# A change to a kernel

A Trainium2 kernel in raw Bass. Each change is traced through the code before it is run; then its result is given, and at the end why.

## The inputs

From the reference program:

~~~python
kernel_name = 'mk_metaformer_d2_conv_nchw384_1a81e6'
~~~

The reference program's inputs, by name, type and shape:

~~~text
x: float32 [4, 384, 32, 32]
L0_conv_x_proj_weight: float32 [4, 44, 384]
L0_conv_dt_projs_weight: float32 [4, 384, 12]
L0_conv_dt_projs_bias: float32 [4, 384]
L0_conv_A_logs: float32 [1536, 16]
L0_conv_Ds: float32 [1536]
L0_conv_ln_weight: float32 [384]
L0_conv_ln_bias: float32 [384]
L0_ffn_c_fc_1: float32 [1536, 32]
L0_ffn_c_fc_2: float32 [1, 12]
L0_ffn_c_proj_1: float32 [32, 1536]
L0_ffn_c_proj_2: float32 [12, 1]
L1_conv_in_proj_w: float32 [1536, 384]
L1_conv_conv_w: float32 [768, 4]
L1_conv_conv_b: float32 [768]
L1_conv_x_proj_w: float32 [56, 768]
L1_conv_dt_proj_w: float32 [768, 24]
L1_conv_dt_proj_b: float32 [768]
L1_conv_A_log: float32 [768, 16]
L1_conv_D: float32 [768]
L1_conv_out_proj_w: float32 [384, 768]
L1_conv_ln_gamma: float32 [384]
L1_conv_ln_beta: float32 [384]
L1_ffn_gate_w: float32 [384, 4]
L1_ffn_gate_b: float32 [4]
L1_ffn_w1: float32 [4, 384, 1536]
L1_ffn_b1: float32 [4, 1536]
L1_ffn_w2: float32 [4, 1536, 384]
L1_ffn_b2: float32 [4, 384]
~~~

## The kernel

This version passes the check below. Parts that the changes do not touch are left out, as marked.

~~~python
from contextlib import ExitStack
import numpy as np
import concourse.bass as bass
import concourse.mybir as mybir
ALU = mybir.AluOpType
ACT = mybir.ActivationFunctionType
AX = mybir.AxisListType
# ... lines 8 to 14 stand in the diff
L = HH * WW
CT = C // P
HALF = 512
NH = L // HALF
N = 16
K0, R0 = 4, 12
DI, R1 = 768, 24
DT1 = DI // P
GROUPS1 = DT1 // CT
BC = 2 * N
TAPS = 4
FF, RANK = 1536, 32
FT = FF // P
KR = C // RANK
E, HID = 4, 1536
HT = HID // P
SLICE = 3
SLICES = HT // SLICE
TT = L // P
VEC = {}
# ... lines 35 to 38 left out
    VEC[_name] = (_at, _at + _n)
    _at += _n
VEC_N = _at
def cols(c):
    return slice(c * HALF, (c + 1) * HALF)
def over_tiles(ap, n=CT):
    return ap.unsqueeze(1).to_broadcast([ap.shape[0], n, ap.shape[1]])
class Named(dict):
    __getattr__ = dict.__getitem__
def tensors(nc, stack, table):
    return {name: stack.enter_context(nc.sbuf_tensor(name, shape, dt)) for name, shape, dt in table}
def semaphores(nc, stack, stage, *signals):
    named = {s: stack.enter_context(nc.semaphore(f"{stage}_{s}")) for s in signals}
    return Named(all=list(named.values()), **named)
class Program:
    def __init__(self, nc, io):
        self.nc, self.io = nc, io
        self.last = None
    def clear_last(self, eng, stage):
        if self.last is not None:
            for s in self.last.all:
                eng.sem_clear(s)
        self.last = stage
def load_half(eng, dst, x, c, loaded):
    eng.dma_start(dst[:, :, cols(c)], x[:, :, cols(c)]).then_inc(loaded[c], 16)
def load_weights(p, m, st, image):
    nc, io = p.nc, p.io
    with nc.Block() as block:
        @block.sync
        def _(eng):
            eng.dma_start(m.ident[:, :], io["ident"]).then_inc(st.small, 16)
            eng.dma_start(m.mean_mat[:, :], io["mean_mat"]).then_inc(st.small, 16)
            eng.dma_start(m.vec[:, :], io["vec"]).then_inc(st.small, 16)
            eng.dma_start(m.kmask[:, :, :], io["kmask"]).then_inc(st.small, 16)
            eng.dma_start(m.emask[0:2 * RANK, :], io["emask"]).then_inc(st.small, 16)
            eng.dma_start(m.c2p[0:2 * RANK, :], io["c2p"]).then_inc(st.small, 16)
            eng.dma_start(m.A0[:, :], io["A0"]).then_inc(st.alog, 16)
            eng.dma_start(m.A1[:, :], io["A1"]).then_inc(st.alog, 16)
# ... lines 77 to 87 stand in the diff
            eng.memset(m.eps5[:, :], 1e-5).then_inc(st.own, 1)
            eng.memset(m.eps6[:, :], 1e-6).then_inc(st.own, 1)
            eng.wait_ge(st.small, 16 * 6)
            for kt in range(CT):
                a = VEC["c2"][0] + kt
                eng.tensor_scalar(m.kin[:, kt, :], m.kmask[:, kt, :], m.vec[:, a:a + 1], None,
# ... lines 94 to 104 stand in the diff
            d = m.vec[:, VEC["D0"][0]:VEC["D0"][1]].rearrange("p (k t) -> p t k", t=CT)
            eng.tensor_reduce(m.Dsum[:, :], d, AX.X, ALU.add).then_inc(st.own, 1)
        @block.scalar
        def _(eng):
            eng.wait_ge(st.alog, 32)
            eng.activation(m.A0[:, :], m.A0[:, :], ACT.Exp).then_inc(st.exped, 1)
            eng.activation(m.A1[:, :], m.A1[:, :], ACT.Exp).then_inc(st.exped, 1)
def layer_norm(p, m, st, src, dst, sq, rstd, eps, loaded=None, fetch=None, aside=None, after=None,
               residual=None, ready=None):
    nc, ps = p.nc, m.ps
    if residual is not None:
        function, scale_at, bias_at = residual[0], VEC[residual[1]][0], VEC[residual[2]][0]
    with nc.Block() as block:
        @block.sync
        def _(eng):
            p.clear_last(eng, st)
            if fetch is not None:
                fetch(eng)
        @block.gpsimd
        def _(eng):
            if aside is not None:
                aside(eng)
        @block.tensor
        def _(eng):
            for c in range(NH):
                if loaded is not None:
                    eng.wait_ge(loaded[c], 16)
# ... lines 132 to 169 left out
        def _(eng):
# ... lines 171 to 180 left out
            if residual is not None and function is not None:
                for c in range(NH):
                    eng.wait_ge(st.normed, c + 1)
                    for k in range(CT):
                        w, b = scale_at + k, bias_at + k
                        eng.activation(dst[:, k, cols(c)], dst[:, k, cols(c)], function, bias=m.vec[:, b:b + 1],
                                       scale=m.vec[:, w:w + 1]).then_inc(st.scaled, 1)
def norms_ahead(p, m, st, images, tiles, normed, sq, rstd, eps):
    nc, ps = p.nc, m.ps
# ... lines 190 to 194 left out
        def _(eng):
            p.clear_last(eng, st)
            for i, x in enumerate(images):
                eng.dma_start(tiles[i], x).then_inc(st.loaded[i], 16)
            for i in range(len(images)):
                eng.wait_ge(st.normed, (i + 1) * NH)
                eng.dma_start(normed[i], tiles[i]).then_inc(st.stored, 16)
            eng.wait_ge(st.stored, 16 * len(images))
# ... lines 203 to 223 left out
        def _(eng):
            for j in range(HALVES + 1):
                if j < HALVES:
                    t, at = half(j)
                    eng.wait_ge(st.mean, j + 1)
                    for k in range(CT):
                        eng.tensor_tensor(t[:, k, at], t[:, k, at], ps[:, j % 4, :], ALU.subtract).then_inc(st.centred, 1)
                if j:
                    t, at = half(j - 1)
                    eng.wait_ge(st.rstd, j)
                    eng.tensor_tensor(t[:, :, at], t[:, :, at], over_tiles(rstd[:, cols((j - 1) % 2)]),
                                      ALU.mult).then_inc(st.normed, 1)
# ... lines 236 to 255 left out
def lane_scans(p, m, st, directions, lanes, rows, turn=None, load_ahead=None):
    nc, ps, low = p.nc, m.ps, m.low
    STEPS = len(lanes) * N
    SLOTS, DRIVES, PRODS, HELD, BRING = 2, 2, 2, 2, 4
# ... lines 260 to 503 left out
            def take(i):
                eng.wait_ge(st.summed, (i + 1) * N)
                if lanes[i].after:
                    eng.wait_ge(st.taken, lanes[i].after)
                lanes[i].take(eng, flat(0)).then_inc(st.taken, 1)
# ... lines 509 to 519 left out
def fused_scans(p, m, g, st, moved, directions, tiles, rows, guests, pattern, out, following=None, turn=None, load_ahead=None):
    nc, ps, low = p.nc, m.ps, m.low
    TILES = tiles
# ... lines 523 to 525 left out
    SLOTS, DRIVES, PRODS, HELD, BRING = 4, 3, 3, 3, 3
# ... lines 527 to 532 left out
    PER = HT
    UNITS = len(guests) * E * PER
    HRING, WRING = 4, 2
# ... lines 536 to 553 left out
        block = TILES * N
        full, at = s // (2 * block), min(s % (2 * block), block)
        both = full * block + at
# ... lines 557 to 559 left out
        at = 0 if reverse(s) else HALF - 1
# ... lines 561 to 606 left out
        before, b = places[place_of[what, k] - SLOTS]
# ... lines 608 to 831 left out
            def gelu(u):
                b = VEC["b1"][0] + u // PER % E * HT + u % PER
                eng.wait_ge(st.hidden, u - u % 2 + 2)
                if u >= HRING:
                    eng.wait_ge(st.down, u - HRING + 1)
                eng.activation(g.h[:, u % HRING, :], hidden(u), ACT.Gelu,
                               bias=m.vec[:, b:b + 1]).then_inc(st.gelu, 1)
# ... lines 839 to 937 left out
            def take(i):
                x, j, c = lane(i)
                eng.wait_ge(st.back, i + 1)
                if i >= TILES:
                    eng.wait_ge(st.taken, i - TILES + 1)
                x.take(eng, j, c, bank("sum", i)).then_inc(st.taken, 1)
# ... lines 944 to 976 left out
def routing(p, m, g, late, st):
    nc, ps = p.nc, m.ps
# ... lines 979 to 981 left out
    TILES = HALF // P
    with nc.Block() as block:
        @block.sync
        def _(eng):
            p.clear_last(eng, st)
# ... lines 987 to 1004 left out
        def _(eng):
            eng.wait_ge(st.step, 3)
            eng.activation(pr[:, :, :], pr[:, :, :], ACT.Exp).then_inc(st.exped, 1)
            for r in range(E * NH):
                e, c = r // NH, r % NH
                eng.wait_ge(st.rows, r + 1)
                eng.activation(g.row[:, e, cols(c)], ps[:, r % 4, :], ACT.Copy).then_inc(st.row_taken, 1)
        @block.gpsimd
        def _(eng):
            rest = slice(L - QUARTER, L)
            eng.tensor_copy(late.x[:, :, :], m.x[:, :, rest]).then_inc(st.aside, 1)
            eng.tensor_copy(late.un[:, :, :], g.un[:, :, rest]).then_inc(st.aside, 1)
            for e in range(E):
                eng.wait_ge(st.row_taken, (e + 1) * NH)
                eng.tensor_copy(late.row[:, e, :], g.row[:, e, rest]).then_inc(st.aside, 1)
        @block.vector
        def _(eng):
# ... lines 1022 to 1034 left out
            eng.wait_ge(st.exped, 1)
# ... lines 1036 to 1038 left out
            for e in range(E):
                first = True
                for o in range(E):
                    if o == e:
                        continue
                    dst = rank[:, :, e] if first else t1[:, :]
# ... lines 1045 to 1047 left out
                    first = False
# ... lines 1049 to 1053 left out
            then(eng.tensor_tensor(g.comb[:, :, :], pr[:, :, :], each(t2[:, :]), ALU.mult))
            for r in range(E * NH):
                e, c = r // NH, r % NH
                if e:
                    eng.wait_ge(st.rows, r - NH + 1)
                for t in range(TILES):
# ... lines 1060 to 1098 stand in the diff
                if s == 0:
# ... lines 1100 to 1223 stand in the diff
        @block.sync
        def _(eng):
            p.clear_last(eng, st)
            if following is not None:
                eng.wait_ge(st.gated, CT)
                eng.dma_start(u, following).then_inc(st.fetched, 16)
                eng.wait_ge(st.fetched, 16)
            if sent is not None:
                eng.wait_ge(sent, 16)
        @block.tensor
        def _(eng):
            for f in range(CT):
                for c in range(NH):
                    for k in range(DT1):
                        if f == 0 and c == 0:
                            eng.wait_ge(st.gated, k + 1)
                        mm = eng.matmul(ps[:, 2 * f + c, :], w_out[:, k, f * P:(f + 1) * P], z[:, k, cols(c)],
                                        start=k == 0, stop=k == DT1 - 1)
                mm.then_inc(st.product, 1)
        @block.vector
        def _(eng):
            for t in range(DT1):
                eng.tensor_tensor(z[:, t, :], z[:, t, :], y[:, t, :], ALU.mult).then_inc(st.gated, 1)
        @block.scalar
        def _(eng):
            for f in range(CT):
                eng.wait_ge(st.product, f + 1)
                eng.activation(out[:, f, :].rearrange("p (c n) -> p c n", c=NH), ps[:, 2 * f:2 * f + 2, :],
                               ACT.Copy).then_inc(st.copied, 1)
# ... lines 1253 to 1261 left out
    for raw, hi, lo in ((g.raw1, g.w1_hi, g.w1_lo), (g.raw2, g.w2_hi, g.w2_lo)):
# ... lines 1263 to 1282 left out
def experts(p, m, g, st, image, out):
    nc, ps = p.nc, m.ps
    UNITS = SLICE * NH
# ... lines 1286 to 1293 left out
        eng.matmul(out_ap, w_hi, x_hi, start=start, stop=False, skip_group_check=True)
        eng.matmul(out_ap, w_hi, x_lo, start=False, stop=False, skip_group_check=True)
        return eng.matmul(out_ap, w_lo, x_hi, start=False, stop=stop, skip_group_check=True)
    with nc.Block() as block:
        @block.sync
        def _(eng):
            p.clear_last(eng, st)
            for i in range(2, E * SLICES):
                eng.wait_ge(st.split, 2 * (i - 1))
                expert_slice(p, g, st, eng, i)
            for c in range(NH):
                eng.wait_ge(st.added, (E - 1) * CT * NH + (c + 1) * CT)
                eng.dma_start(out[:, :, cols(c)], g.tmp[:, c * CT:(c + 1) * CT, :]).then_inc(image.stored, 16)
        @block.gpsimd
        def _(eng):
            for i in range(1, E * SLICES):
                low_weights(g, st, eng, i)
        @block.scalar
        def _(eng):
            def gelu(i, v):
                e, s, u = i // SLICES, i % SLICES, i * UNITS + v
                t = s * SLICE + v // NH
                b = VEC["b1"][0] + e * HT + t
                eng.wait_ge(st.hidden, u + 1)
                if u >= RING:
                    eng.wait_ge(st.h_split, u - RING + 1)
                eng.activation(g.hid[:, u % RING, :], ps[:, 6 + u % 2, :], ACT.Gelu,
                               bias=m.vec[:, b:b + 1]).then_inc(st.gelu, 1)
            def high(i):
                slot = i % 2
                eng.wait_ge(st.got[slot], 32 * (i // 2 + 1))
                for raw, hi in ((g.raw1, g.w1_hi), (g.raw2, g.w2_hi)):
                    if i >= 2:
                        eng.wait_ge(st.down, (i - 1) * UNITS)
                        eng.wait_ge(st.split, 2 * (i - 1))
                    eng.activation(hi[:, slot, :, :], raw[:, slot, :, :], ACT.Copy).then_inc(st.high, 1)
# ... lines 1330 to 1340 left out
        def _(eng):
# ... lines 1342 to 1406 left out
            def accumulate(e, c):
                for f in range(CT):
# ... lines 1409 to 1412 left out
                    dst = m.x[:, f, cols(c)] if e < E - 1 else g.tmp[:, c * CT + f, :]
# ... lines 1414 to 1420 left out
            PER_EXPERT = SLICES * UNITS
            for u in range(ALL):
# ... lines 1423 to 1433 left out
                e, at = u // PER_EXPERT, u % PER_EXPERT
# ... lines 1435 to 1444 left out
        def _(eng):
# ... lines 1446 to 1453 left out
            def up(i, v):
# ... lines 1455 to 1471 left out
            def down(i, v):
# ... lines 1473 to 1482 left out
                mm.then_inc(st.down, 1)
# ... lines 1484 to 1497 left out
def build(nc, io, out, rows, half_rows, normed):
    with ExitStack() as ctx:
        p = Program(nc, io)
        banks = ctx.enter_context(nc.psum_tensor("banks", [P, 8, HALF], F32))
        resident = tensors(nc, ctx, [
                ("x", [P, CT, L], F32), ("vec", [P, VEC_N], F32), ("ident", [P, P], F32), ("mean_mat", [P, P], F32),
# ... lines 1504 to 1513 stand in the diff
        s_norm = [stage("norm_a", *ln), stage("norm_b", *ln)]
        s_scan = stage("scan", "projected", "ones", "low", "stored", "dt", "magnitude", "exped", "logged", "delta", "du",
                       "turned", "kept", "kept_held", "decay", "dbu", "scanned", "prod", "pooled", "summed", "copied",
                       "back", "taken", "loaded", "hidden", "gelu", "down", "evicted", "accumulated", "ahead",
                       "w1_0", "w1_1", "w2_0", "w2_1", *(f"b{i}" for i in range(4)), *(f"c{i}" for i in range(N // 2)))
        s_scan.b = [s_scan[f"b{i}"] for i in range(4)]
# ... lines 1520 to 1527 stand in the diff
                        *(f"loaded{i}" for i in range(B - 1)))
        s_ahead.loaded = [s_ahead[f"loaded{i}"] for i in range(B - 1)]
        s_moe = stage("moe", "ones", "got0", "got1", "scores", "step", "exped", "u_high", "u_split", "high", "split", "hidden", "gelu", "h_high", "h_split", "down",
                      "diag", "rows", "row_taken", "weighed", "added")
# ... lines 1532 to 1539 stand in the diff
            def _(eng):
                p.clear_last(eng, None)
        with ExitStack() as conv:
            m = Named(ps=banks, **resident, **tensors(nc, conv, [
                    ("h", [P, CT, L], F32),
                    ("prod", [P, CT, L], F32),
                    ("Bb", [P, 2, L], F32), ("Cb", [P, 2, L], F32),
                    ("big", [P, 4 * CT, L], F32)]))
            rstd = m.Cb[:, 0, :]
            u, ut, ys = m.big[:, 0:CT, :], m.big[:, CT:2 * CT, :], m.big[:, 2 * CT:3 * CT, :]
            un = m.big[:, 3 * CT:4 * CT, :]
            xin, z = m.big[:, 0:DT1, :], m.big[:, DT1:2 * DT1, :]
            def scan_tensors(stack, name):
                made = tensors(nc, stack, [
# ... lines 1554 to 1558 left out
            def first_image():
# ... lines 1560 to 1573 left out
                for d, (k, take) in enumerate(order):
                    src = ut if k % 2 else u
# ... lines 1576 to 1582 left out
                    lane_scans(p, scan_tensors(scans, "first"), s_scan, directions, lanes, rows, turn=(u, ut))
            def half_scan_tensors(stack, name):
                made = tensors(nc, stack, [
# ... lines 1586 to 1589 left out
                return Named(m, B=[m.Bb[:, 0, :], m.Bb[:, 1, :], m.Cb[:, 0, :]],
                             dBu=m.h[:, 0:2, :].rearrange("p a (b n) -> p (a b) n", n=HALF)[:, 0:3, :],
                             held=m.h[:, 1:3, :].rearrange("p a (b n) -> p (a b) n", n=HALF)[:, 1:4, :],
                             prods=m.prod[:, 0:2, :].rearrange("p a (b n) -> p (a b) n", n=HALF)[:, 0:3, :],
                             turned_sum=m.prod[:, 1, cols(1)], **named)
            def expert_tensors(stack, name):
                made = tensors(nc, stack, [(f"w1_{name}", [P, 2, CT, SLICE * P], F32), (f"w2_{name}", [P, 2, SLICE, C], F32)])
                named = {key[:-len(name) - 1]: t for key, t in made.items()}
# ... lines 1598 to 1632 stand in the diff
                    shared_scans(name, late, before, following)
                layer_norm(p, m, s_norm[0], m.h, m.h, m.prod, rstd, m.eps5, residual=(None, "gamma", "beta"))
            def whole_scans(name, following):
                with ExitStack() as scans:
                    ms = scan_tensors(scans, name + "_1")
# ... lines 1638 to 1647 left out
                    lane_scans(p, ms, s_scan, mamba, lanes, rows,
                               load_ahead=lambda eng, done: eng.dma_start(w_out, p.io["w_out"]).then_inc(done, 16))
# ... lines 1650 to 1678 left out
            def decay_0(k):
                def at(j, n):
# ... lines 1681 to 1683 left out
            def to_scans(name, g, late):
                layer_norm(p, m, s_norm[1], m.x, un, m.prod, rstd, m.eps5)
                with ExitStack() as route:
                    made = tensors(nc, route, [
# ... lines 1688 to 1717 left out
        with ExitStack() as moe:
# ... lines 1719 to 1731 left out
            layer_norm(p, m, s_norm[1], m.x, g.un, g.tmp[:, :, :].rearrange("p (k c) n -> p k (c n)", c=NH), g.row[:, 0, :], m.eps5,
                       fetch=lambda eng: [expert_slice(p, g, s_moe, eng, i) for i in range(2)],
# ... lines 1734 to 1738 left out
            def _(eng):
                eng.wait_ge(s_image.stored, 16 * NH)
                for s in s_image.all:
                    eng.sem_clear(s)
                p.clear_last(eng, None)
def kernel(**inputs):
# ... lines 1745 to 1755 left out
    vec = {
        "D0": a["L0_conv_Ds"].reshape(K0 * CT, P).T,
        "D1": a["L1_conv_D"].reshape(DT1, P).T,
        "conv_w": rows(a["L1_conv_conv_w"], DT1).reshape(P, -1), "conv_b": a["L1_conv_conv_b"].reshape(DT1, P).T,
        "ln_w": a["L0_conv_ln_weight"].reshape(CT, P).T, "ln_b": a["L0_conv_ln_bias"].reshape(CT, P).T,
        "gamma": a["L1_conv_ln_gamma"].reshape(CT, P).T, "beta": a["L1_conv_ln_beta"].reshape(CT, P).T,
# ... lines 1762 to 1766 left out
    block = np.arange(C)[:, None] // KR == np.arange(RANK)[None]
# ... lines 1768 to 1772 left out
        "kmask": rows(np.tile(block.astype(np.float32), (1, 3)), CT),
        "emask": np.tile(block.T.astype(np.float32), (2, 1)),
        "c2p": np.tile(a["L0_ffn_c_proj_2"][:, 0], (2 * RANK, RANK)),
# ... lines 1776 to 1781 left out
        "fc1": np.tile(a["L0_ffn_c_fc_1"].T, (3, 1)),
# ... lines 1783 to 1790 left out
    io = {n[:-3]: nc.dram_tensor(n, v.shape, mybir.dt.from_np(v.dtype), kind="ExternalInput").ap()
          for n, v in arrays.items()}
    out = nc.dram_tensor("out", (B, P, CT, L), F32, kind="ExternalOutput").ap()
    rows = nc.dram_tensor("rows", (2, BC, L), F32, kind="Internal").ap()
    half_rows = nc.dram_tensor("half_rows", (2, BC, HALF), F32, kind="Internal").ap()
    normed = nc.dram_tensor("normed", (B, P, CT, L), F32, kind="Internal").ap()
# ... lines 1797 to 1800 left out
~~~

## The check

Each version is built for the chip and then run in the instruction-level simulator with its race detector on. The run must end, and the outputs must be finite and agree with the reference within bounds. A version can fail by a data race, a semaphore race, a deadlock, NaN or inf, wrong values, a read of memory that it has not written, or a refusal by the build. The simulator fills memory that was never written with NaN and refuses most reads of bytes that still belong to an earlier tile.

## Change 1, to the kernel above

~~~diff
--- before.py
+++ after.py
@@ -8,7 +8,7 @@
 F32 = mybir.dt.float32
 F32R = mybir.dt.float32r
 BF16 = mybir.dt.bfloat16
-EXP_LN = "natural_log_exp_and_others"
+EXP_LN, GELU, SILU = "natural_log_exp_and_others", "gelu_and_others", "silu_and_others"
 P = 128
 QUARTER = 256
 B, C, HH, WW = 4, 384, 32, 32
@@ -77,11 +77,11 @@
             eng.dma_start(m.w0x[:, :, :, :], io["w0x"]).then_inc(st.big, 16)
             eng.dma_start(m.lowk[BC:BC + 1 + R0, 0:K0 * C], io["dtw0"]).then_inc(st.big, 16)
             eng.dma_start(m.lowk[BC:BC + 1 + R1, K0 * C:K0 * C + DI], io["dtw1"]).then_inc(st.big, 16)
-            eng.dma_start(m.fc2[:, :, :], io["proj1"]).then_inc(st.kron, 16)
+            eng.dma_start(m.proj1[:, :, :], io["proj1"]).then_inc(st.big, 16)
             eng.dma_start(m.w1x[:, :, :], io["w1x"]).then_inc(st.big, 16)
             for c in range(NH):
                 load_half(eng, m.x, io["x"][0], c, image.loaded)
-            eng.wait_ge(st.big, 16 * 4)
+            eng.wait_ge(st.big, 16 * 5)
             p.clear_last(eng, st)
         @block.vector
         def _(eng):
@@ -94,11 +94,6 @@
                                   ALU.mult).then_inc(st.own, 1)
             eng.tensor_tensor(m.kout[0:2 * RANK, :], m.emask[0:2 * RANK, :], m.c2p[0:2 * RANK, :],
                               ALU.mult).then_inc(st.own, 1)
-            eng.wait_ge(st.kron, 16)
-            eng.tensor_copy(m.proj1[:, :, 0:RANK], m.fc2[:, :, :]).then_inc(st.split, 1)
-            eng.wait_ge(st.split, 1)
-            eng.tensor_tensor(m.proj1[:, :, RANK:2 * RANK], m.fc2[:, :, :], m.proj1[:, :, 0:RANK].bitcast(F32),
-                              ALU.subtract).then_inc(st.own, 1)
             eng.wait_ge(st.exped, 2)
             eng.tensor_scalar(m.A0[:, :], m.A0[:, :], -1.0, None, ALU.mult).then_inc(st.own, 1)
             eng.tensor_scalar(m.A1[:, :], m.A1[:, :], -1.0, None, ALU.mult).then_inc(st.own, 1)
@@ -1060,39 +1055,71 @@
                     tile = c * TILES + t
                     eng.tensor_scalar(g.diag[:, tile, :], m.ident[:, :], g.comb[:, tile, e:e + 1], None,
                                       ALU.mult).then_inc(st.diag, 1)
-def kron_raw(m):
-    return m.big[:, 0:2, :].rearrange("p a n -> p (a n)")[0:3 * RANK, 0:FF]
-def kron_weights(m, st, eng):
-    raw, w_up = kron_raw(m), m.kron_up
-    eng.wait_ge(st.raw, 16)
-    eng.tensor_copy(w_up[0:3 * RANK, :], raw).then_inc(st.w_up, 1)
-    eng.wait_ge(st.w_up, 1)
-    eng.tensor_tensor(w_up[2 * RANK:3 * RANK, :], raw[2 * RANK:3 * RANK, :],
-                      w_up[2 * RANK:3 * RANK, :].bitcast(F32), ALU.subtract).then_inc(st.w_up, 1)
-def kron_ffn(p, m, st, u, w):
+def between_scans(p, m, st, t, ys, xin, z, x=None, moved=None):
     nc, ps = p.nc, m.ps
-    SLOTS = 4
-    HRING = 4
-    hid = m.prod[:, 0:2, :].rearrange("p a (b n) -> p (a b) n", n=HALF)
-    z, g, h_hi, h_lo, w_up = m.kron_z, m.Bb[:, 1, :], m.kron_h_hi, m.kron_h_lo, m.kron_up
+    FIRST, SECOND, THIRD = 0, 2, 4
+    MEAN, VAR = (0, 1, 4, 5, 6, 6), (2, 3, 6, 7, 5, 7)
+    UPS, HRING, XRING = (2, 3, 4), 4, 2
+    UNITS = NH * FT
+    OUTS = (2, 3, 4, 0, 1, 5)
+    PRODUCTS = 2 * DT1
+    EPS = (m.eps5, m.eps5, m.eps6)
+    rest = slice(L - 2 * QUARTER, L - QUARTER)
+    rstd, sq = m.Cb[:, 0, :], m.prod
+    g = m.Bb[:, 1, :]
+    h = [m.Bb[:, 0, cols(0)], m.Bb[:, 0, cols(1)], m.Cb[:, 1, cols(0)], m.Cb[:, 1, cols(1)]]
+    vec = m.vec
+    def norm_of(q):
+        return ((ys, ys), (m.x, m.h), (m.x, m.h))[q // NH]
+    def acc(f, c):
+        return m.prod[:, f % 3, cols(c)]
+    def out_bank(r):
+        return ps[:, OUTS[r % len(OUTS)], :]
     with nc.Block() as block:
         @block.sync
         def _(eng):
             p.clear_last(eng, st)
+            eng.dma_start(t.up_raw, p.io["fc1"]).then_inc(st.raw, 16)
+            eng.dma_start(t.w_raw, p.io["w_in"]).then_inc(st.loaded, 16)
+            if x is not None:
+                eng.wait_ge(moved.sent, 16 * (L // QUARTER - 1))
+                eng.dma_start(m.x[:, :, rest], x[:, :, rest]).then_inc(moved.reloaded, 16)
         @block.gpsimd
         def _(eng):
+            eng.memset(t.halo[:, 0, :, :], 0.0).then_inc(st.zeros, 1)
+            eng.wait_ge(st.raw, 16)
+            eng.tensor_copy(t.w_up[0:3 * RANK, :], t.up_raw).then_inc(st.w_up, 1)
+            eng.wait_ge(st.w_up, 1)
+            eng.tensor_tensor(t.w_up[2 * RANK:3 * RANK, :], t.up_raw[2 * RANK:3 * RANK, :],
+                              t.w_up[2 * RANK:3 * RANK, :].bitcast(F32), ALU.subtract).then_inc(st.w_up, 1)
+            eng.wait_ge(st.w_up, 2)
             eng.wait_ge(st.loaded, 16)
             for k in range(CT):
-                eng.tensor_copy(w.w_in_hi[:, k, :], w.raw[:, k, :]).then_inc(st.w_in, 1)
+                eng.tensor_copy(t.w_hi[:, k, :], t.w_raw[:, k, :]).then_inc(st.w_in, 1)
                 eng.wait_ge(st.w_in, 2 * k + 1)
-                eng.tensor_tensor(w.w_in_lo[:, k, :], w.raw[:, k, :], w.w_in_hi[:, k, :].bitcast(F32),
+                eng.tensor_tensor(t.w_lo[:, k, :], t.w_raw[:, k, :], t.w_hi[:, k, :].bitcast(F32),
                                   ALU.subtract).then_inc(st.w_in, 1)
-                eng.wait_ge(st.w_in, 2 * k + 2)
         @block.tensor
         def _(eng):
-            for c in range(NH):
+            def mean(q):
+                src, c = norm_of(q)[0], q % NH
+                if q // NH == 1:
+                    eng.wait_ge(st.added, c + 1)
+                if q // NH == 2:
+                    eng.wait_ge(st.widened, (c + 1) * CT)
                 for k in range(CT):
-                    mm = eng.matmul(ps[0:3 * RANK, c, :], m.kin[:, k, :], u[:, k, cols(c)], start=k == 0, stop=k == CT - 1)
+                    mm = eng.matmul(ps[:, MEAN[q], :], m.mean_mat[:, :], src[:, k, cols(c)], start=k == 0, stop=k == CT - 1)
+                mm.then_inc(st.mean, 1)
+            def variance(q):
+                for k in range(CT):
+                    eng.wait_ge(st.squared, q * CT + k + 1)
+                    mm = eng.matmul(ps[:, VAR[q], :], m.mean_mat[:, :], sq[:, k, cols(q % NH)], start=k == 0,
+                                    stop=k == CT - 1)
+                mm.then_inc(st.variance, 1)
+            def narrow(c):
+                eng.wait_ge(st.normed, SECOND + c + 1)
+                for k in range(CT):
+                    mm = eng.matmul(ps[0:3 * RANK, c, :], m.kin[:, k, :], m.h[:, k, cols(c)], start=k == 0, stop=k == CT - 1)
                 mm.then_inc(st.narrow, 1)
             def up(s):
                 c, f = s // FT, s % FT
@@ -1100,124 +1127,234 @@
                     eng.wait_ge(st.w_up, 2)
                 if f == 0:
                     eng.wait_ge(st.z, 2 * (c + 1))
-                if s >= SLOTS:
-                    eng.wait_ge(st.gelu, s - SLOTS + 1)
-                eng.matmul(ps[:, 2 + s % SLOTS, :], w_up[0:3 * RANK, f * P:(f + 1) * P],
-                           z[0:3 * RANK, cols(c)], start=True, stop=True).then_inc(st.up, 1)
+                if s >= len(UPS):
+                    eng.wait_ge(st.gelu, s - len(UPS) + 1)
+                eng.matmul(ps[:, UPS[s % len(UPS)], :], t.w_up[0:3 * RANK, f * P:(f + 1) * P], t.z[0:3 * RANK, cols(c)],
+                           start=True, stop=True).then_inc(st.up, 1)
             def down(s):
                 c, f = s // FT, s % FT
-                eng.wait_ge(st.split, s + 1)
-                eng.matmul(ps[0:2 * RANK, 6 + c, :], m.proj1[:, f, :], h_hi[:, s % HRING, :], start=f == 0, stop=False,
-                           skip_group_check=True)
-                eng.matmul(ps[0:2 * RANK, 6 + c, :], m.proj1[:, f, :], h_lo[:, s % HRING, :], start=False,
-                           stop=f == FT - 1, skip_group_check=True).then_inc(st.down, 1)
+                eng.wait_ge(st.gelu, s + 1)
+                eng.matmul(ps[0:RANK, 6 + c, :], m.proj1[:, f, :], h[s % HRING], start=f == 0, stop=f == FT - 1,
+                           skip_group_check=True).then_inc(st.down, 1)
             def widen(c):
                 eng.wait_ge(st.g, c + 1)
                 for k in range(CT):
                     s = c * CT + k
                     if s >= 2:
-                        eng.wait_ge(st.added, s - 1)
-                    eng.matmul(ps[:, s % 2, :], m.kout[0:2 * RANK, k * P:(k + 1) * P], g[0:2 * RANK, cols(c)],
+                        eng.wait_ge(st.widened, s - 1)
+                    eng.matmul(ps[:, s % 2, :], m.kout[0:RANK, k * P:(k + 1) * P], g[0:RANK, cols(c)],
                                start=True, stop=True).then_inc(st.wide, 1)
+            def product(c, f):
+                r = c * PRODUCTS + f
+                if f == 0:
+                    eng.wait_ge(st.split, c + 1)
+                if r == 0:
+                    eng.wait_ge(st.w_in, 2 * CT)
+                if r == 3:
+                    eng.wait_ge(st.widened, NH * CT)
+                if r >= len(OUTS):
+                    old = r - len(OUTS)
+                    eng.wait_ge(st.silu_z if old % 2 else st.first, old // 2 + 1)
+                at = (f // 2) * P + (DI if f % 2 else 0)
+                for k in range(CT):
+                    w_hi, w_lo = t.w_hi[:, k, at:at + P], t.w_lo[:, k, at:at + P]
+                    u_hi, u_lo = t.u_hi[:, k, cols(c)], t.u_lo[:, k, cols(c)]
+                    eng.matmul(out_bank(r), w_hi, u_hi, start=k == 0, stop=False, skip_group_check=True)
+                    eng.matmul(out_bank(r), w_hi, u_lo, start=False, stop=False, skip_group_check=True)
+                    mm = eng.matmul(out_bank(r), w_lo, u_hi, start=False, stop=k == CT - 1, skip_group_check=True)
+                mm.then_inc(st.product, 1)
+            mean(FIRST)
+            mean(FIRST + 1)
+            variance(FIRST)
+            variance(FIRST + 1)
+            mean(SECOND)
+            mean(SECOND + 1)
+            variance(SECOND)
+            variance(SECOND + 1)
+            narrow(0)
             up(0)
             up(1)
-            for s in range(NH * FT):
-                if s + 2 < NH * FT:
+            narrow(1)
+            for s in range(UNITS):
+                if s + 2 < UNITS:
                     up(s + 2)
                 down(s)
+                if s == FT + 1:
+                    widen(0)
+                if s == FT + 4:
+                    mean(THIRD)
+                if s == FT + 8:
+                    variance(THIRD)
+            widen(1)
             for c in range(NH):
-                widen(c)
+                for f in range(PRODUCTS):
+                    product(c, f)
+                    if c == 0 and f == 0:
+                        mean(THIRD + 1)
+                    if c == 0 and f == 2:
+                        variance(THIRD + 1)
         @block.scalar
         def _(eng):
-            for s in range(NH * FT):
+            eng.preload_act_table_set(EXP_LN)
+            def square(q):
+                dst, c = norm_of(q)[1], q % NH
+                for k in range(CT):
+                    eng.wait_ge(st.centred, q * CT + k + 1)
+                    eng.activation(sq[:, k, cols(c)], dst[:, k, cols(c)], ACT.Square).then_inc(st.squared, 1)
+            def inverse_root(q):
+                eng.wait_ge(st.variance, q + 1)
+                eng.activation(rstd[:, cols(q % NH)], ps[:, VAR[q], :], ACT.Ln,
+                               bias=EPS[q // NH][:, :]).then_inc(st.logged, 1)
+                eng.wait_ge(st.logged, q + 1)
+                eng.activation(rstd[:, cols(q % NH)], rstd[:, cols(q % NH)], ACT.Exp, scale=-0.5).then_inc(st.rstd, 1)
+            def scaled_gelu(c):
+                eng.wait_ge(st.normed, c + 1)
+                for k in range(CT):
+                    w, b = VEC["ln_w"][0] + k, VEC["ln_b"][0] + k
+                    eng.activation(ys[:, k, cols(c)], ys[:, k, cols(c)], ACT.Gelu, bias=vec[:, b:b + 1],
+                                   scale=vec[:, w:w + 1]).then_inc(st.scaled, 1)
+            def gelu(s):
                 eng.wait_ge(st.up, s + 1)
                 if s >= HRING:
-                    eng.wait_ge(st.split, s - HRING + 1)
-                eng.activation(hid[:, s % HRING, :], ps[:, 2 + s % SLOTS, :], ACT.Gelu).then_inc(st.whole, 1)
-                if s >= HRING:
                     eng.wait_ge(st.down, s - HRING + 1)
-                eng.activation(h_hi[:, s % HRING, :], ps[:, 2 + s % SLOTS, :], ACT.Gelu).then_inc(st.gelu, 1)
+                eng.activation(h[s % HRING], ps[:, UPS[s % len(UPS)], :], ACT.Gelu).then_inc(st.gelu, 1)
+            def high(c):
+                eng.wait_ge(st.normed, THIRD + c + 1)
+                eng.activation(t.u_hi[:, :, cols(c)], m.h[:, :, cols(c)], ACT.Copy).then_inc(st.high, 1)
+            def take(c, f):
+                n, r = c * DT1 + f, c * PRODUCTS + 2 * f
+                at, b = VEC["conv_w"][0] + f * TAPS + TAPS - 1, VEC["conv_b"][0] + f
+                eng.wait_ge(st.product, r + 1)
+                if n >= XRING:
+                    eng.wait_ge(st.tap, (n - XRING + 1) * (TAPS - 1))
+                eng.activation(t.xs[:, n % XRING, TAPS - 1:], out_bank(r), ACT.Copy).then_inc(st.copied, 1)
+                if c:
+                    eng.wait_ge(st.halo, f + 1)
+                else:
+                    eng.wait_ge(st.zeros, 1)
+                    eng.activation(t.halo[:, 1, f, :], out_bank(r)[:, HALF - TAPS + 1:], ACT.Copy).then_inc(st.halo, 1)
+                eng.activation(t.xs[:, n % XRING, 0:TAPS - 1], t.halo[:, c, f, :], ACT.Copy).then_inc(st.copied, 1)
+                if n >= 3:
+                    eng.wait_ge(st.silu_x, n - 2)
+                eng.activation(acc(f, c), out_bank(r), ACT.Identity, bias=vec[:, b:b + 1],
+                               scale=vec[:, at:at + 1]).then_inc(st.first, 1)
+            def gate(c, f):
+                r = c * PRODUCTS + 2 * f + 1
+                eng.wait_ge(st.product, r + 1)
+                eng.activation(z[:, f, cols(c)], out_bank(r), ACT.Silu).then_inc(st.silu_z, 1)
+            def silu_x(c, f):
+                n = c * DT1 + f
+                eng.wait_ge(st.tap, (n + 1) * (TAPS - 1))
+                eng.activation(xin[:, f, cols(c)], acc(f, c), ACT.Silu).then_inc(st.silu_x, 1)
+            square(FIRST)
+            square(FIRST + 1)
+            inverse_root(FIRST)
+            inverse_root(FIRST + 1)
+            eng.preload_act_table_set(GELU)
+            scaled_gelu(0)
+            scaled_gelu(1)
+            eng.preload_act_table_set(EXP_LN)
+            square(SECOND)
+            square(SECOND + 1)
+            inverse_root(SECOND)
+            inverse_root(SECOND + 1)
+            eng.preload_act_table_set(GELU)
+            for s in range(UNITS):
+                gelu(s)
+                if s == FT + 6:
+                    square(THIRD)
+                if s == FT + 9:
+                    eng.preload_act_table_set(EXP_LN)
+                    inverse_root(THIRD)
+                    eng.preload_act_table_set(GELU)
+            eng.preload_act_table_set(EXP_LN)
+            high(0)
+            square(THIRD + 1)
+            inverse_root(THIRD + 1)
+            eng.preload_act_table_set(SILU)
+            for n in range(NH * DT1):
+                c, f = n // DT1, n % DT1
+                if n == 1:
+                    high(1)
+                take(c, f)
+                gate(c, f)
+                if n:
+                    silu_x((n - 1) // DT1, (n - 1) % DT1)
+            silu_x(NH - 1, DT1 - 1)
         @block.vector
         def _(eng):
-            for c in range(NH):
+            def centre(q):
+                (src, dst), c = norm_of(q), q % NH
+                eng.wait_ge(st.mean, q + 1)
+                for k in range(CT):
+                    eng.tensor_tensor(dst[:, k, cols(c)], src[:, k, cols(c)], ps[:, MEAN[q], :],
+                                      ALU.subtract).then_inc(st.centred, 1)
+            def normalize(q):
+                dst, c = norm_of(q)[1], q % NH
+                eng.wait_ge(st.rstd, q + 1)
+                eng.wait_ge(st.centred, (q + 1) * CT)
+                eng.tensor_tensor(dst[:, :, cols(c)], dst[:, :, cols(c)], over_tiles(rstd[:, cols(c)]),
+                                  ALU.mult).then_inc(st.normed, 1)
+            def residual(c):
+                eng.wait_ge(st.scaled, (c + 1) * CT)
+                if x is not None:
+                    eng.wait_ge(moved.reloaded, 16 * (L // QUARTER))
+                eng.tensor_tensor(m.x[:, :, cols(c)], m.x[:, :, cols(c)], ys[:, :, cols(c)], ALU.add).then_inc(st.added, 1)
+            def take_narrow(c):
                 eng.wait_ge(st.narrow, c + 1)
-                eng.tensor_copy(z[0:3 * RANK, cols(c)], ps[0:3 * RANK, c, :]).then_inc(st.z, 1)
+                eng.tensor_copy(t.z[0:3 * RANK, cols(c)], ps[0:3 * RANK, c, :]).then_inc(st.z, 1)
                 eng.wait_ge(st.z, 2 * c + 1)
-                eng.tensor_tensor(z[RANK:2 * RANK, cols(c)], ps[RANK:2 * RANK, c, :],
-                                  z[RANK:2 * RANK, cols(c)].bitcast(F32), ALU.subtract).then_inc(st.z, 1)
-            for s in range(NH * FT):
-                eng.wait_ge(st.gelu, s + 1)
-                eng.wait_ge(st.whole, s + 1)
-                if s >= HRING:
-                    eng.wait_ge(st.down, s - HRING + 1)
-                eng.tensor_tensor(h_lo[:, s % HRING, :], hid[:, s % HRING, :], h_hi[:, s % HRING, :].bitcast(F32),
-                                  ALU.subtract).then_inc(st.split, 1)
-            for c in range(NH):
+                eng.tensor_tensor(t.z[RANK:2 * RANK, cols(c)], ps[RANK:2 * RANK, c, :],
+                                  t.z[RANK:2 * RANK, cols(c)].bitcast(F32), ALU.subtract).then_inc(st.z, 1)
+            def take_down(c):
                 eng.wait_ge(st.down, (c + 1) * FT)
-                eng.tensor_copy(g[0:2 * RANK, cols(c)], ps[0:2 * RANK, 6 + c, :]).then_inc(st.g, 1)
-            for c in range(NH):
+                eng.tensor_copy(g[0:RANK, cols(c)], ps[0:RANK, 6 + c, :]).then_inc(st.g, 1)
+            def add_wide(c):
                 for k in range(CT):
                     s = c * CT + k
                     eng.wait_ge(st.wide, s + 1)
-                    eng.tensor_tensor(m.x[:, k, cols(c)], m.x[:, k, cols(c)], ps[:, s % 2, :], ALU.add).then_inc(st.added, 1)
-def in_projection(p, m, st, w, u, xin, z):
-    nc, ps = p.nc, m.ps
-    SETS = 4
-    acc = m.prod
-    with nc.Block() as block:
-        @block.sync
-        def _(eng):
-            p.clear_last(eng, st)
-        @block.tensor
-        def _(eng):
-            for f in range(2 * DT1):
-                if f >= SETS:
-                    t = (f - SETS) // 2
-                    eng.wait_ge(st.silu_z if f % 2 else st.tap, t + 1 if f % 2 else TAPS * (t + 1))
-                at = (f // 2) * P + (DI if f % 2 else 0)
-                for c in range(NH):
-                    if f == 0:
-                        eng.wait_ge(st.split, c + 1)
-                    for k in range(CT):
-                        out_ap = ps[:, 2 * (f % SETS) + c, :]
-                        w_hi, w_lo = w.w_in_hi[:, k, at:at + P], w.w_in_lo[:, k, at:at + P]
-                        u_hi, u_lo = w.u_in_hi[:, k, cols(c)], w.u_in_lo[:, k, cols(c)]
-                        eng.matmul(out_ap, w_hi, u_hi, start=k == 0, stop=False, skip_group_check=True)
-                        eng.matmul(out_ap, w_hi, u_lo, start=False, stop=False, skip_group_check=True)
-                        mm = eng.matmul(out_ap, w_lo, u_hi, start=False, stop=k == CT - 1, skip_group_check=True)
-                mm.then_inc(st.product, 1)
-        @block.vector
-        def _(eng):
-            for c in range(NH):
+                    eng.tensor_tensor(m.x[:, k, cols(c)], m.x[:, k, cols(c)], ps[:, s % 2, :],
+                                      ALU.add).then_inc(st.widened, 1)
+            def low(c):
                 eng.wait_ge(st.high, c + 1)
-                eng.tensor_tensor(w.u_in_lo[:, :, cols(c)], u[:, :, cols(c)], w.u_in_hi[:, :, cols(c)].bitcast(F32),
+                eng.tensor_tensor(t.u_lo[:, :, cols(c)], m.h[:, :, cols(c)], t.u_hi[:, :, cols(c)].bitcast(F32),
                                   ALU.subtract).then_inc(st.split, 1)
-            for t in range(DT1):
-                f = 2 * t
-                x = ps[:, 2 * (f % SETS):2 * (f % SETS) + 2, :].rearrange("p c n -> p (c n)")
-                a = acc[:, t % 3, :]
-                at, b = VEC["conv_w"][0] + t * TAPS, VEC["conv_b"][0] + t
-                eng.wait_ge(st.product, f + 1)
-                if t >= 3:
-                    eng.wait_ge(st.silu_x, t - 2)
-                eng.tensor_scalar(a, x, m.vec[:, at + TAPS - 1:at + TAPS], m.vec[:, b:b + 1], ALU.mult,
-                                  ALU.add).then_inc(st.tap, 1)
+            def taps(c, f):
+                n, a = c * DT1 + f, acc(f, c)
+                eng.wait_ge(st.copied, 2 * (n + 1))
+                eng.wait_ge(st.first, n + 1)
                 for s in range(1, TAPS):
-                    eng.wait_ge(st.tap, TAPS * t + s)
-                    i = eng.scalar_tensor_tensor(out=a[:, s:L], in0=x[:, 0:L - s], scalar=m.vec[:, at + TAPS - 1 - s:at + TAPS - s],
-                                                 in1=a[:, s:L], op0=ALU.mult, op1=ALU.add)
-                    i.then_inc(st.tap, 1)
-        @block.scalar
-        def _(eng):
-            for c in range(NH):
-                eng.activation(w.u_in_hi[:, :, cols(c)], u[:, :, cols(c)], ACT.Copy).then_inc(st.high, 1)
-            for t in range(DT1):
-                f = 2 * t + 1
-                eng.wait_ge(st.product, f + 1)
-                eng.activation(z[:, t, :].rearrange("p (c n) -> p c n", c=NH), ps[:, 2 * (f % SETS):2 * (f % SETS) + 2, :],
-                               ACT.Silu).then_inc(st.silu_z, 1)
-                eng.wait_ge(st.tap, TAPS * (t + 1))
-                eng.activation(xin[:, t, :], acc[:, t % 3, :], ACT.Silu).then_inc(st.silu_x, 1)
+                    at = VEC["conv_w"][0] + f * TAPS + TAPS - 1 - s
+                    if s > 1:
+                        eng.wait_ge(st.tap, n * (TAPS - 1) + s - 1)
+                    eng.scalar_tensor_tensor(out=a, in0=t.xs[:, n % XRING, TAPS - 1 - s:TAPS - 1 - s + HALF],
+                                             scalar=vec[:, at:at + 1], in1=a, op0=ALU.mult,
+                                             op1=ALU.add).then_inc(st.tap, 1)
+            centre(FIRST)
+            centre(FIRST + 1)
+            normalize(FIRST)
+            normalize(FIRST + 1)
+            residual(0)
+            residual(1)
+            centre(SECOND)
+            centre(SECOND + 1)
+            normalize(SECOND)
+            normalize(SECOND + 1)
+            take_narrow(0)
+            take_narrow(1)
+            take_down(0)
+            add_wide(0)
+            centre(THIRD)
+            normalize(THIRD)
+            take_down(1)
+            low(0)
+            add_wide(1)
+            centre(THIRD + 1)
+            normalize(THIRD + 1)
+            for n in range(NH * DT1):
+                taps(n // DT1, n % DT1)
+                if n == 0:
+                    low(1)
 def out_projection(p, m, st, w_out, y, z, out, sent=None, following=None, u=None):
     nc, ps = p.nc, m.ps
     with nc.Block() as block:
@@ -1504,10 +1641,10 @@
                 ("eps5", [P, 1], F32), ("eps6", [P, 1], F32), ("Dsum", [P, CT], F32),
                 ("kin", [P, CT, 3 * RANK], F32), ("kout", [P, C], F32), ("A0", [P, K0 * N * CT], F32),
                 ("A1", [P, N * DT1], F32), ("w0x", [P, K0, CT, BC + R0], F32), ("lowk", [P, K0 * C + DI], F32),
-                ("proj1", [P, FT, 2 * RANK], F32R), ("w1x", [P, DT1, BC + R1], F32)])
+                ("proj1", [P, FT, RANK], F32), ("w1x", [P, DT1, BC + R1], F32)])
         def stage(name, *signals):
             return semaphores(nc, ctx, name, *signals)
-        s_load = stage("load", "small", "alog", "kron", "big", "split", "own", "exped")
+        s_load = stage("load", "small", "alog", "big", "own", "exped")
         ln = ("fetched", "mean", "centred", "squared", "variance", "logged", "rstd", "normed", "scaled", "added")
         s_image = stage("image", "stored", "loaded0", "loaded1")
         s_image.loaded = (s_image.loaded0, s_image.loaded1)
@@ -1520,8 +1657,9 @@
         s_scan.c = [s_scan[f"c{i}"] for i in range(N // 2)]
         s_scan.w1, s_scan.w2 = (s_scan.w1_0, s_scan.w1_1), (s_scan.w2_0, s_scan.w2_1)
         s_route = stage("route", "aside", "ones", "scores", "step", "exped", "diag", "rows", "row_taken")
-        s_ffn = stage("ffn", "loaded", "w_in", "raw", "w_up", "narrow", "z", "up", "whole", "gelu", "split", "down", "g", "wide", "added")
-        s_xz = stage("xz", "high", "split", "product", "tap", "silu_z", "silu_x")
+        s_mid = stage("mid", "mean", "centred", "squared", "variance", "logged", "rstd", "normed", "scaled", "added", "raw", "w_up",
+                      "loaded", "w_in", "narrow", "z", "up", "gelu", "down", "g", "wide", "widened", "high", "split",
+                      "product", "copied", "first", "tap", "halo", "zeros", "silu_z", "silu_x")
         s_out = stage("out", "gated", "product", "copied", "fetched")
         s_moved = stage("moved", "sent", "reloaded")
         s_ahead = stage("ahead", "mean", "centred", "squared", "variance", "logged", "rstd", "normed", "stored",
@@ -1532,8 +1670,7 @@
         s_moe.got = [s_moe.got0, s_moe.got1]
         with ExitStack() as once:
             m = Named(ps=banks, **resident, **tensors(nc, once, [
-                ("kmask", [P, CT, 3 * RANK], F32), ("emask", [P, C], F32), ("c2p", [P, C], F32),
-                    ("fc2", [P, FT, RANK], F32)]))
+                ("kmask", [P, CT, 3 * RANK], F32), ("emask", [P, C], F32), ("c2p", [P, C], F32)]))
             load_weights(p, m, s_load, s_image)
         with nc.Block() as block:
             @block.sync
@@ -1598,35 +1735,19 @@
                 return Named(h=m.Cb[:, 1, :].rearrange("p (r n) -> p r n", r=4),
                              tmp=m.prod[:, 2, 0:CT * QUARTER].rearrange("p (f n) -> p f n", f=CT), **named)
             def from_scans(name, late=None, before=None, x=None, following=None):
-                rest = slice(L - 2 * QUARTER, L - QUARTER)
-                def last_chunk(eng):
-                    eng.wait_ge(s_moved.sent, 16 * (L // QUARTER - 1))
-                    eng.dma_start(m.x[:, :, rest], x[:, :, rest]).then_inc(s_moved.reloaded, 16)
-                layer_norm(p, m, s_norm[0], ys, ys, m.prod, rstd, m.eps5, residual=(ACT.Gelu, "ln_w", "ln_b"),
-                           fetch=None if x is None else last_chunk,
-                           ready=None if x is None else (s_moved.reloaded, 16 * (L // QUARTER)))
+                raw = m.big[:, 0:DT1, :].rearrange("p a n -> p (a n)")
+                with ExitStack() as wide:
+                    made = tensors(nc, wide, [
+                        ("w_hi_" + name, [P, CT, 2 * DI], F32R), ("w_lo_" + name, [P, CT, 2 * DI], F32R),
+                        ("u_hi_" + name, [P, CT, L], F32R), ("u_lo_" + name, [P, CT, L], F32R),
+                        ("z_" + name, [P, L], F32R), ("w_up_" + name, [P, FF], F32R),
+                        ("xs_" + name, [P, 2, HALF + TAPS - 1], F32), ("halo_" + name, [P, 2, DT1, TAPS - 1], F32)])
+                    t = Named(w_raw=raw[:, 0:CT * 2 * DI].rearrange("p (k n) -> p k n", k=CT),
+                              up_raw=raw[0:3 * RANK, CT * 2 * DI:CT * 2 * DI + FF],
+                              **{key[:-len(name) - 1]: made[key] for key in made})
+                    between_scans(p, m, s_mid, t, ys, xin, z, x, s_moved)
                 if x is not None:
-                    p.last = Named(all=s_norm[0].all + s_moved.all)
-                w_raw = m.big[:, DT1:2 * DT1, :].rearrange("p a n -> p (a n)")[:, 0:CT * 2 * DI]
-                w_raw = w_raw.rearrange("p (k n) -> p k n", k=CT)
-                with ExitStack() as wide:
-                    w = Named(raw=w_raw, **{key: t for key, t in zip(("w_in_hi", "w_in_lo"), tensors(nc, wide, [
-                        ("w_in_hi" + name, [P, CT, 2 * DI], F32R), ("w_in_lo" + name, [P, CT, 2 * DI], F32R)]).values())})
-                    with ExitStack() as kron:
-                        made = tensors(nc, kron, [
-                            ("kron_z" + name, [P, L], F32R), ("kron_h_hi" + name, [P, 4, HALF], F32R),
-                            ("kron_h_lo" + name, [P, 4, HALF], F32R), ("kron_up" + name, [P, FF], F32R)])
-                        mk = Named(m, **{key[:-len(name)]: t for key, t in made.items()})
-                        def fetch(eng):
-                            eng.dma_start(kron_raw(m), io["fc1"]).then_inc(s_ffn.raw, 16)
-                            eng.dma_start(w.raw, io["w_in"]).then_inc(s_ffn.loaded, 16)
-                        layer_norm(p, m, s_norm[1], m.x, m.h, m.prod, rstd, m.eps5, fetch=fetch,
-                                   aside=lambda eng: kron_weights(mk, s_ffn, eng))
-                        kron_ffn(p, mk, s_ffn, m.h, w)
-                    made = tensors(nc, wide, [("u_in_hi" + name, [P, CT, L], F32R), ("u_in_lo" + name, [P, CT, L], F32R)])
-                    w = Named(w, **{key[:-len(name)]: t for key, t in made.items()})
-                    layer_norm(p, m, s_norm[0], m.x, m.h, m.prod, rstd, m.eps6)
-                    in_projection(p, m, s_xz, w, m.h, xin, z)
+                    p.last = Named(all=s_mid.all + s_moved.all)
                 if before is None:
                     whole_scans(name, following)
                 else:
~~~

### Trace

1. Hunks in order.
 - Header: adds the names `GELU` and `SILU`.
 - `load_weights`: `proj1` is loaded directly on `st.big`, whose wait becomes 16 * 5; the fc2 split is gone.
 - `kron_*` and `in_projection` are replaced by one block, `between_scans`. It uses all 8 PSUM banks, `prod`, `h`, `Bb`, `Cb`, `big`, `m.x` and tile group `t`.
 - Residents: `proj1` becomes [P, FT, RANK] F32. `s_load` loses two signals; `s_mid` (31) replaces `s_ffn` (15) and `s_xz` (6). `fc2` goes.
 - `from_scans` allocates `w_hi, w_lo, u_hi, u_lo, z, w_up, xs, halo` and maps raw weights onto `big[:, 0:DT1]`.

2. Loads. Increments on `big` come from w0x, lowk twice, proj1 and w1x: 5 × 16 = 80, which matches the wait. `fc2` was [P, FT, RANK] and took `io["proj1"]`, so the shape agrees. The removed `kron` and `split` waits leave with their block. `down` now pairs F32 `proj1` with F32 `h`. `widen` uses `kout[0:RANK]`; `emask` is `np.tile(block.T, (2, 1))`, so rows 0..31 are one complete copy, and the missing low half is no longer needed. This closes.

3. Space. Wide tiles: w 2 × 18432, u 2 × 12288, z 4096, w_up 6144, xs 4120, halo 144 = 75944 bytes. The old peak was 36864 + 26624 = 63488.
 Residents without `vec`: x 12288, ident and mean_mat 1024, eps and Dsum 20, kin 1152, kout 1536, A0 768, A1 384, w0x 2112, lowk 9216, proj1 1536, w1x 1344 = 31380. Conv tensors: 12288 + 12288 + 8192 + 8192 + 49152 = 90112. Sum 197436 plus `vec`, against about 208 KiB = 212992.
 The live `late` tiles (x, un, row) are allocated in left-out lines; at 3072 + 3072 + 4096 the sum is 207676 plus `vec`. That fits, narrowly; what else lives there is unseen. Semaphores grow by about 8, and the printed stages total roughly 150.

4. Raw weights in `big`. `w_raw` takes 4608 of 6144 elements and `up_raw` takes 1536: exactly full. They cover the old u and ut, while ys is tiles 6..8 and is untouched. Does `silu_x` overwrite `xin` before gpsimd has read the weights? PE waits `st.w_in` at 2 * CT = 6 in product 0, and gpsimd reaches w_in only after `eng.wait_ge(st.w_up, 2)`; ScalarE writes xin after `product`. The removed `wait_ge(st.w_in, 2 * k + 2)` is harmless: the next wait of 3 needs copy 0, subtract 0 and copy 1. The z output covers ys, whose last reader `residual` precedes `added`, hence every product.

5. Norms 0 to 3. Means use banks 0, 1, 4, 5 and variances 2, 3, 6, 7. Can mean(2) read m.x early? It waits `added` 1, which follows `scaled` 3 and, with x, `reloaded` 64 (three earlier DMAs plus the one here). Is `rstd` overwritten before normalize(0) has read it? inverse_root(2) follows variance 3, from squares of centre(2), from mean(2), from added, from scaled, from normed 1. `sq` reuse is held by `wait_ge(st.variance, q + 1)` on ScalarE. All closed.

6. FFN. narrow(0) writes bank 0 after normed 3, so centre(0) has finished. up(0), up(1) and up(2) use banks 2, 3 and 4; Ln on 2 and 3 and centre on 4 are ordered by that normed wait. narrow(1) waits normed 4, before down for c = 1 enters bank 7. up(3) waits gelu 1, freeing bank 2. up(12) waits z 4. gelu(4) waits down 1, freeing h[0]. The h pieces are Bb[:, 0] and Cb[:, 1], g is Bb[:, 1], rstd is Cb[:, 0]: disjoint. Earlier contents of these were scan rings, and data kept by `late` must already survive a fused scan over them.

7. Interleaving in c = 1. Could the third norm deadlock?
 - PE at s = 13 does widen(0), needing g 1 from down 12; VectorE is already at take_down(0). Its third product waits widened 1, supplied by add_wide(0).
 - mean(4) after down(16) waits widened 3 and writes bank 6, which take_down(0) read before g 1.
 - ScalarE squares after gelu(18), needing up(18), which PE issued at s = 16 ahead of mean(4). PE goes on to variance(4) in bank 5 after down(20), needing only gelu 21.
 - ScalarE takes the Ln after gelu(21); up(21) was issued at s = 19. VectorE then passes normalize(4) and waits down 24, which PE reaches.
 No cycle.

8. Last FFN part. widen(1) waits g 2, then needs widened 2, 3, 4. VectorE does low(0) first, waiting high 1, issued by ScalarE after its last gelu and normed 5. add_wide(1) then brings widened to 6. product(0) enters bank 2 after the last gelu read there; mean(5) reuses bank 6 after centre(4); variance(5) uses bank 7 after take_down(1). r = 3 and 4 take banks 0 and 1 behind `wait_ge(st.widened, NH * CT)`; r = 5 takes bank 5, whose Ln preceded square(5), which variance(5) awaited. ScalarE needs no product until after inverse_root(5), so three products ahead of it do not block.

9. Product ring. r = 6 waits first 1, r = 7 waits silu_z 1, r = 23 has old = 17 and waits silu_z 9. The `first` activation is last among the ScalarE reads of its bank, and VectorE no longer reads those banks. Product r = 12 waits split 2; low(1) follows taps(0), and high(1) runs at n = 1. ScalarE gets there with product 2, so PE is not stuck.

10. Convolution. xs index 3 + j holds x[j], so tap s reads x[j - s] with weight TAPS - 1 - s: correct. Half 1 reads halo[:, 1, f], written from bank columns 509..511 of half 0, guarded by halo f + 1. Half 0 reads zeros behind `wait_ge(st.zeros, 1)`.
 xs slot 0 at n = 2 waits tap 3; at n = 11 the wait is 30, so taps(9) are complete. acc at n = 3 waits silu_x 1, and n = 6 moves to the other columns. Could acc overwrite `sq` still in use? ScalarE waited variance 6 first. taps(n) waits copied 2(n + 1) and first n + 1, both written in order by ScalarE, a strict FIFO queue in the Trainium skill's tensor engine page. In-place taps wait on each predecessor.

11. Legality and stage clears. GpSimd touches only SBUF, as the Trainium skill's PSUM page requires. Each VectorE operation has at most one PSUM input. F32R operands meet F32R, and F32 meets F32. The preload helper and set names rest on left-out lines and the builder; the cheap functions Copy and Identity are fillers of every set. `p.last` includes `s_moved` when x is given, and s_mid is cleared by the next stage.

12. Weighing. No ordering or value fault was found. The riskiest new access is bank 6 shared by down, mean(4) and mean(5); `wait_ge(st.g, c + 1)` and `wait_ge(st.squared, q * CT + k + 1)` close it. The residual risk is SBUF space in left-out allocations. A pass is expected.

Verdict before the run: it passes the check (chance of passing: 80 in 100).

### Result

The version passed the check. It also gave the right result on a Trainium2 chip.

## Why change 1 passed

A near version failed with a data race:

~~~text
RaceCondition: Serialization hazard (Pool instruction with Q7 core 0 reading SBUF partitions 64-79 then Pool instruction with Q7 core 4 reading SBUF partitions 64-79): the earlier instruction is Pool instruction #273 and engine Pool is only synchronized with Pool instructions through #272 when the current instruction issues; two Q7 cores both reading, or both writing, the same 16 SBUF partitions at the same time can corrupt data and hang the Pool engine (seen on trn2 hardware). Make the Pool engine wait for the earlier instruction's completion before it issues the current one.
Earlier instruction:
[cut]
~~~

From that version to this one:

~~~diff
--- before.py
+++ after.py
@@ -1093,4 +1093,5 @@
             eng.tensor_tensor(t.w_up[2 * RANK:3 * RANK, :], t.up_raw[2 * RANK:3 * RANK, :],
                               t.w_up[2 * RANK:3 * RANK, :].bitcast(F32), ALU.subtract).then_inc(st.w_up, 1)
+            eng.wait_ge(st.w_up, 2)
             eng.wait_ge(st.loaded, 16)
             for k in range(CT):
~~~

The place where the merged block could most easily have broken is the gpsimd stream, between the `t.w_up` subtract and the first `t.w_hi` copy. The subtract works on `t.w_up[2 * RANK:3 * RANK, :]`, partitions 64 to 95; counted from that start, core 0 serves 64 to 79. The copy `t.w_hi[:, k, :]` starts at partition 0, so core 4 serves 64 to 79.

`eng.wait_ge(st.w_up, 2)` holds the copy until the subtract's increment, the second on `w_up`, has arrived. `eng.wait_ge(st.loaded, 16)` orders a DMA only.

The near version lacks that one line. Its message names core 0, then core 4, both reading partitions 64-79, with Pool synchronized only through the instruction before the earlier one. That is this subtract followed by the first copy: the cut message does not print the pair, but the one added line waits for nothing beyond the subtract, and only the subtract starts at partition 64. Neither of the two instructions writes bytes that the other reads or writes, so no data dependency asks for the wait. The rule, from the message, is that two Q7 cores may not both read, or both write, the same 16 partitions at once.

The other neighbours are covered too: `eng.wait_ge(st.w_up, 1)` separates the copy into `t.w_up` from the subtract, and `eng.wait_ge(st.w_in, 2 * k + 1)` separates operations that both start at partition 0.

The trace in hindsight. The forecast was right, but no step closed the Pool core hazard. Step 4 quotes `eng.wait_ge(st.w_up, 2)` only as part of the chain that protects `xin`; step 11 checks that GpSimd stays in SBUF and never compares start partitions.

Step 7 is true at "VectorE is already at take_down(0)", though it gives no reason: PE passes up(12), which waits for z 4, before widen(0), and the fourth z increment ends take_narrow(1), which comes directly before take_down(0).

Step 1 is false in its count of `s_ffn`: the removed line lists 14 signals, not 15. With 31 in `s_mid`, 6 in `s_xz` and two gone from `s_load`, the semaphores grow by 9, which step 3's "about 8" allows.

Step 3's recounted terms hold: 75944, 31380, 90112, 197436. It rested on left-out `late` tiles and `vec`; the build settles that fit. Step 11 left the preload helper open; the pass settles it. Step 4's remark that dropping `wait_ge(st.w_in, 2 * k + 2)` is harmless stands, since those operations share start 0.

To carry over. When gpsimd instructions with different start partitions are placed next to each other, map each operand's Q7 cores from its own start, and look for a completion wait between them even where they share no data.
